# A change to a kernel

A Trainium2 kernel in raw Bass. Each change is traced through the code before it is run; then its result is given, and at the end why.

## The kernel

This version passes the check below. Parts that the changes do not touch are left out, as marked.

~~~python
from contextlib import ExitStack
import concourse.bass as bass
from concourse import mybir
ALU = mybir.AluOpType
ACT = mybir.ActivationFunctionType
AX = mybir.AxisListType
F32 = mybir.dt.float32
F32R = mybir.dt.float32r
F16 = mybir.dt.float16
BF16 = mybir.dt.bfloat16
I32 = mybir.dt.int32
U32 = mybir.dt.uint32
P = 128
CH = 512
def make_identity(nc, pool, ident, zeroed, done):
    nc.gpsimd.memset(ident[:], 0.0).then_inc(zeroed, 1)
    pool.wait_ge(zeroed, 1)
# ... lines 18 to 26 stand in the diff
        sb = lambda n, s, d: ctx.enter_context(nc.sbuf_tensor(n, s, d))
        sem = lambda n: ctx.enter_context(nc.semaphore(n))
        wv_raw = sb("wv_raw", [P, H * E], F32)
        wv_hi = sb("wv_hi", [P, H * E], F32R)
        wv_lo = sb("wv_lo", [P, H * E], F32R)
# ... lines 32 to 38 stand in the diff
        v_ready, vhi_done, vlo_done = sem("v_ready"), sem("vhi_done"), sem("vlo_done")
        bias_added = sem("bias_added")
        block = ctx.enter_context(nc.Block())
# ... lines 42 to 51 stand in the diff
            nc.gpsimd.memset(V[:, :, :, E:E + 1], 1.0).then_inc(ones_ready, 1)
            pool.wait_ge(ones_ready, 1)
        @block.scalar
        def _(act):
            act.dma_start(wv_raw[:].rearrange("d (h e) -> d h e", e=E), wv.rearrange("h d e -> d h e")).then_inc(wv_in, 16)
            act.dma_start(bp_row[:], bp.rearrange("(o n) -> o n", o=1).broadcast_to((P, P))).then_inc(bp_in, 16)
            act.wait_ge(wv_in, 16)
            nc.scalar.copy(wv_hi[:], wv_raw[:]).then_inc(wvhi_ready, 1)
            for g in range(T // 4):
                act.wait_ge(turned, g + 1)
                nc.scalar.copy(xhi[:, g * CH:(g + 1) * CH], ps_t[g % 2][:]).then_inc(xhi_ready, 1)
# ... lines 63 to 69 stand in the diff
            dve.wait_ge(wvhi_ready, 1)
            nc.vector.tensor_tensor(wv_lo[:], wv_raw[:], wv_hi[:].bitcast(F32), ALU.subtract).then_inc(wvlo_ready, 1)
            for g in range(T // 4):
                dve.wait_ge(xhi_ready, g + 1)
                nc.vector.tensor_tensor(xlo[:, g * CH:(g + 1) * CH], ps_t[g % 2][:],
                                        xhi[:, g * CH:(g + 1) * CH].bitcast(F32), ALU.subtract).then_inc(xlo_ready, 1)
# ... lines 76 to 84 stand in the diff
            dve.wait_ge(bias_added, 1)
        @block.tensor
        def _(pe):
            pe.wait_ge(x_in, 16)
            pe.wait_ge(ident_ready, 1)
            for g in range(T // 4):
                if g >= 2:
                    pe.wait_ge(xlo_ready, g - 1)
                for j in range(4):
                    last = nc.tensor.transpose(ps_t[g % 2][:, j * P:(j + 1) * P], X[:, 4 * g + j, :], ident[:])
                last.then_inc(turned, 1)
            pe.wait_ge(wvlo_ready, 1)
            for n in range(T * H // HB):
                t, hb = n // (H // HB), n % (H // HB)
                if hb == 0:
                    pe.wait_ge(xlo_ready, t // 4 + 1)
                if n >= 4:
                    pe.wait_ge(vlo_done, n - 3)
                out, ws = ps_v[n % 4][:], slice(hb * CH, (hb + 1) * CH)
                xs = slice(t * P, (t + 1) * P)
                nc.tensor.matmul(out, xlo[:, xs], wv_hi[:, ws], start=True, stop=False)
# ... lines 106 to 114 stand in the diff
    PAIRS_ALL = PAIRS * persist["B"]
    UNITS = N // P
    SCALE = float(E) ** -0.5
    DEN = E
    MAX_IN = [[0, 0, 0, 0, 1, 1, 2, 2], [1, 1, 2, 1, 1, 2, 1, 1]]
    MAX_N = 2 * UNITS
    PV_TO = [0, 4, 9, 14, 18, 23, 28, 32]
    GROUP_AT = {3: 0, 5: 1, 7: 2}
    POOL_UNITS = (0, 2, 4, 6)
    OT_AT, Y_AT = 3, 5
    Q0_AT, Q1_AT, K0_AT, K1_AT = 2, 4, 6, 7
    NPU = len(POOL_UNITS)
    NDU = UNITS - NPU
    with ExitStack() as ctx:
        sb = lambda n, s, d: ctx.enter_context(nc.sbuf_tensor(n, s, d))
        ps = lambda n: ctx.enter_context(nc.psum_tensor(n, [P, CH], F32))
        sem = lambda n: ctx.enter_context(nc.semaphore(n))
        probs = sb("probs", [P, 2, UNITS, CH], F32)
        probs_lo = sb("probs_lo", [P, 2, UNITS, CH], F16)
        ka = [sb(f"ka{i}", [P, N], F32R) for i in range(2)]
        kb = [sb(f"kb{i}", [P, N], F32R) for i in range(2)]
        qa = [sb(f"qa{i}", [P, N], F32R) for i in range(2)]
        qb = [sb(f"qb{i}", [P, N], F32R) for i in range(2)]
# ... lines 138 to 149 stand in the diff
        bank_s = [ps(f"bank_s{i}") for i in range(2)]
        bank_m = [ps(f"bank_m{i}") for i in range(2)]
        bank_o = [ps(f"bank_o{i}") for i in range(2)]
        bank_x = [ps(f"bank_x{i}") for i in range(2)]
        ones_ready = sem("kb_ones_ready")
        staged = sem("weights_staged")
        x_filled = [sem(f"bank_x{i}_filled") for i in range(2)]
# ... lines 157 to 162 stand in the diff
        s_filled, exp_done = sem("scores_ready"), sem("exp_done")
        lo_dve, lo_pool = sem("probs_lo_by_vector"), sem("probs_lo_by_gpsimd")
        pv_done, rden_ready, o_taken, o_added = sem("pv_done"), sem("rden_ready"), sem("o_taken"), sem("o_added")
        y_added = sem("y_added")
        raw_in = sem("weights_raw_in")
        zeros, zeros_ready = sb("zeros", [P, P], F32), sem("zeros_ready")
        wstep = sem("weights_hi_staged")
        block = ctx.enter_context(nc.Block())
        HEAD_DMAS = 16 * 6
        def over_steps(eng, step, before, after):
            before()
            step(0, 0, first=True)
            step(0, 1, first=True)
            with eng.Fori(0, PAIRS_ALL - 1) as i:
                step(i, 2)
                step(i, 3)
                step(i + 1, 0)
                step(i + 1, 1)
            step(PAIRS_ALL - 1, 2, last=True)
            step(PAIRS_ALL - 1, 3, last=True)
            after()
        x0_base = lambda i: 4 * i - 2
        x1_base = lambda i: 4 * i + 2
        @block.sync
        def _(sp):
            value = lambda v: v if isinstance(v, int) else sp.snap(v)
            def load_head(h, i, used_up=0):
                parts, used_up = value(4 * i + 4), value(used_up)
                if not (isinstance(used_up, int) and used_up == 0):
                    sp.wait_ge(s_filled, used_up)
                sp.wait_ge(lo_made, parts)
                rows = slice(h * E, (h + 1) * E)
                f = lambda a: a.bitcast(F32)
                for dst, src in ((ka[h][0:E, :], t_hi["k"]), (qa[h][0:E, :], t_hi["q"]), (qa[h][E:P, :], t_hi["q"]),
                                 (ka[h][E:P, :], t_lo["k"]), (kb[h][0:E, :], t_hi["k"]), (qb[h][0:E, :], t_lo["q"])):
                    sp.dma_start(f(dst), f(src[rows, :])).then_inc(head_in[h], 16)
            def load_row(h, c, n):
                sp.wait_ge(c_ready, n + 1)
                dst = qb[h][E:E + 1, c * CH:(c + 1) * CH].bitcast(F32).rearrange("o (p t) -> o p t", t=4)
                sp.dma_start(dst, negmax[:, 2 * h + c, :].bitcast(F32)).then_inc(row_in[2 * h + c], 16)
            def load_weights(i):
                first_head = value((i % PAIRS) * 2)
                if not (isinstance(i, int) and i == 0):
                    sp.wait_ge(staged, i)
# ... lines 207 to 228 stand in the diff
        @block.tensor
        def _(pe):
            def project(which, c, i, bank, use):
                pe.wait_ge(staged, i + 1)
                if not (isinstance(use, int) and use == 0):
                    pe.wait_ge(x_taken[bank], use)
                col = ((i // PAIRS) % persist["B"]) * N + c * CH
                out, xs = bank_x[bank][:], bass.ds(col, CH)
                nc.tensor.matmul(out, w_lo[which][:], xhi[:, xs], start=True, stop=False)
                nc.tensor.matmul(out, w_hi[which][:], xlo[:, xs], start=False, stop=False)
                nc.tensor.matmul(out, w_hi[which][:], xhi[:, xs], start=False, stop=True).then_inc(x_filled[bank], 1)
            def max_scores(h, j, n):
                if not (isinstance(n, int) and n < 2):
                    pe.wait_ge(m_reduced, n - 1)
                qt, half = j // 2, j % 2
                qs = qa[h][:, (qt // 4) * CH:(qt // 4 + 1) * CH].rearrange("d (p t) -> d t p", t=4)[:, qt % 4, :]
# ... lines 245 to 269 stand in the diff
                    else:
                        last.then_inc(pv_done, 1)
            def turn_o(i, c, use):
                pe.wait_ge(o_added, 4 * i + c + 3)
                pe.wait_ge(x_taken[0], use)
                for t in range(4):
                    last = nc.tensor.transpose(bank_x[0][:, t * P:(t + 1) * P], o_pair[:, c, t, :], ident[:])
                last.then_inc(x_filled[0], 1)
# ... lines 278 to 287 stand in the diff
                    project(w, c, 0, bank, use)
                pe.wait_ge(head_in[0], HEAD_DMAS)
                for j in range(MAX_N):
                    max_scores(0, j, j)
            def step(i, s, first=False, last=False):
                h, c = s // 2, s % 2
                j = sum(MAX_IN[0]) if c else 0
                for u in range(UNITS):
                    n = 32 * i + 8 * s + u
                    if u == 0:
                        pe.wait_ge(row_in[s], 16 * (i + 1))
                        if s == 0 and first:
                            pe.wait_ge(ones_ready, 1)
                    if not (first and s == 0 and u < 2):
                        pe.wait_ge(exp_done, n - 1)
                    ks, qs = slice(u * P, (u + 1) * P), slice(c * CH, (c + 1) * CH)
                    nc.tensor.matmul(bank_s[u % 2][:], kb[h][0:E + 1, ks], qb[h][0:E + 1, qs], start=True, stop=False)
                    nc.tensor.matmul(bank_s[u % 2][:], ka[h][:, ks], qa[h][:, qs], start=False, stop=True).then_inc(s_filled, 1)
                    if not (last and h == 1):
                        for _ in range(MAX_IN[c][u]):
                            if j == 0:
                                pe.wait_ge(head_in[1 - h], HEAD_DMAS * (i + 1 + h))
                            max_scores(1 - h, j, MAX_N * (2 * i + h + 1) + j)
                            j += 1
                    if not (first and s == 0):
                        pi, psn = (i, s - 1) if s else (i - 1, 3)
                        times_v(pi, psn, PV_TO[u - 1] if u else 0, PV_TO[u])
                    if s == 0:
                        if u == Q0_AT:
                            project("q", 0, i + 1, 1, 3 if first else x1_base(i))
                        if u == Q1_AT:
                            project("q", 1, i + 1, 1, 4 if first else x1_base(i) + 1)
                        if u == K0_AT:
                            project("k", 0, i + 1, 0, 1 if first else x0_base(i) + 2)
                        if u == K1_AT:
                            project("k", 1, i + 1, 1, 5 if first else x1_base(i) + 2)
                    if not first and s < 2:
# ... lines 325 to 327 left out
                        if u == Y_AT:
                            if s == 0:
                                times_wp(i - 1, 0, 0, b0 + 1, b0 + 1)
                            else:
                                times_wp(i - 1, 1, 1, x1_base(i) + 3, b0 + 1)
            def after():
                i = PAIRS_ALL
                times_v(i - 1, 3, 0, 4 * UNITS)
# ... lines 336 to 338 left out
                times_wp(i - 1, 1, 1, x1_base(i), x0_base(i) + 3)
            over_steps(pe, step, before, after)
        @block.scalar
        def _(act):
            def take_part(which, c, bank, filled, n):
                act.wait_ge(x_filled[bank], filled)
                cs = slice(c * CH, (c + 1) * CH)
                if not (isinstance(n, int) and n < 2):
                    act.wait_ge(lo_made, n - 1)
                nc.scalar.copy(full[:, c, :], bank_x[bank][:])
                nc.scalar.copy(t_hi[which][:, cs], bank_x[bank][:]).then_inc(x_taken[bank], 1)
            def take_o(i, s, qt):
                act.wait_ge(rden_ready, 16 * i + 4 * s + qt + 1)
                src = bank_o[qt % 2][:]
                out = o_parts[:, s % 2, qt, :]
                nc.scalar.activation(out[:, 0:E], src[:, 0:E], ACT.Copy, scale=rden[:, qt:qt + 1])
                nc.scalar.activation(out[:, E:P], src[:, E + 1:P + 1], ACT.Copy, scale=rden[:, qt:qt + 1]).then_inc(o_taken, 1)
            def take_turned(filled):
                act.wait_ge(x_filled[0], filled)
                nc.scalar.copy(o_turned[:], bank_x[0][:]).then_inc(x_taken[0], 1)
# ... lines 359 to 361 left out
            def step(i, s, first=False, last=False):
                c = s % 2
                for u in range(UNITS):
# ... lines 365 to 367 left out
                    if u == 0:
                        if not (first and s < 2):
                            bi, bs = (i, s - 2) if s >= 2 else (i - 1, s + 2)
                            take_o(bi, bs, 3)
                    if u in GROUP_AT and not (first and s == 0):
                        bi, bs = (i, s - 1) if s else (i - 1, 3)
                        if u == 3 and not first:
                            act.wait_ge(o_added, 4 * i + (1 if s == 2 else s - 2))
                        take_o(bi, bs, GROUP_AT[u])
                    if s == 0:
                        at = {Q0_AT + 1: ("q", 0, 1, 0, 3), Q1_AT + 1: ("q", 1, 1, 1, 4), K0_AT: ("k", 0, 0, 2, 1), K1_AT: ("k", 1, 1, 2, 5)}
                        if u in at:
                            w, ch, bank, k, use0 = at[u]
# ... lines 381 to 383 left out
                            use = use0 if first else (x0_base(i) if bank == 0 else x1_base(i)) + k
                            order = list(at).index(u)
                            take_part(w, ch, bank, use + 1, 4 * (i + 1) + order)
                    if not first and s < 2 and u == OT_AT + 1:
# ... lines 388 to 398 left out
        def _(dve):
            def reduce(j, n):
                dve.wait_ge(m_filled, n + 1)
                nc.vector.tensor_reduce(maxes[:, j // 2, j % 2:j % 2 + 1], bank_m[j % 2][:], AX.X, ALU.max).then_inc(m_reduced, 1)
            def negate(h, c, j0, n, rows):
                dve.wait_ge(m_reduced, j0)
                if not (isinstance(rows, int) and rows < 4):
                    dve.wait_ge(row_in[2 * h + c], n)
                nc.vector.tensor_reduce(negmax[:, 2 * h + c, :], maxes[:, 4 * c:4 * c + 4, :], AX.X, ALU.max,
                                        negate=True).then_inc(c_ready, 1)
            def invert(i, s, qt):
                dve.wait_ge(pv_done, 16 * i + 4 * s + qt + 1)
                nc.vector.reciprocal(rden[:, qt:qt + 1], bank_o[qt % 2][:, DEN:DEN + 1]).then_inc(rden_ready, 1)
            def add_y(i, c, bank, filled):
                dve.wait_ge(x_filled[bank], filled)
                x_flat = X[:].rearrange("p t d -> p (t d)")
                at = ((i // PAIRS) * TB + 4 * c) * P
                xs = x_flat[:, bass.ds(at, CH)]
                nc.vector.tensor_tensor(xs, xs, bank_x[bank][:], ALU.add).then_inc(x_taken[bank], 1)
            def before():
                for h in range(2):
                    last = nc.vector.memset(kb[h][E:E + 1, :].bitcast(F32), 1.0)
                last.then_inc(ones_ready, 1)
# ... lines 422 to 425 left out
            def step(i, s, first=False, last=False):
                h, c = s // 2, s % 2
                j = sum(MAX_IN[0]) if c else 0
                for u in range(UNITS):
                    if not (last and h == 1):
                        for _ in range(MAX_IN[c][u]):
# ... lines 432 to 434 left out
                            if j == MAX_N // 2 or j == MAX_N:
                                negate(1 - h, j // MAX_N, base + j, 16 * (i + h), 0 if first else 4)
                    if u not in POOL_UNITS:
# ... lines 438 to 440 left out
                        hi = p.bitcast(BF16).rearrange("p (q two) -> p q two", two=2)[:, :, 1]
                        nc.vector.tensor_tensor(probs_lo[:, c, u, :], p, hi, ALU.subtract).then_inc(lo_dve, 1)
                    if u == 0 and not (first and s < 2):
                        bi, bs = (i, s - 2) if s >= 2 else (i - 1, s + 2)
                        invert(bi, bs, 3)
                    if u in GROUP_AT and not (first and s == 0):
                        bi, bs = (i, s - 1) if s else (i - 1, 3)
                        invert(bi, bs, GROUP_AT[u])
                    if not first and s < 2 and u == Y_AT + 1:
                        if s == 0:
                            add_y(i - 1, 0, 0, x0_base(i) + 2)
                        else:
                            add_y(i - 1, 1, 1, x1_base(i) + 4)
            def after():
# ... lines 455 to 459 left out
                add_y(i - 1, 1, 1, x1_base(i) + 1)
                dve.wait_ge(x_taken[1], x1_base(i) + 1)
            over_steps(dve, step, before, after)
        @block.gpsimd
        def _(pool):
            def stage(i):
# ... lines 466 to 470 left out
                for w in "qk":
                    last = nc.gpsimd.tensor_tensor(w_lo[w][:], w_raw[w][:], w_hi[w][:].bitcast(F32), ALU.subtract)
                last.then_inc(staged, 1)
            def make_lo(which, c, bank, taken):
                pool.wait_ge(x_taken[bank], taken)
                cs = slice(c * CH, (c + 1) * CH)
                nc.gpsimd.tensor_tensor(t_lo[which][:, cs], full[:, c, :], t_hi[which][:, cs].bitcast(F32),
                                        ALU.subtract).then_inc(lo_made, 1)
            def add_o(i, s):
                pool.wait_ge(o_taken, 16 * i + 4 * s + 4)
                h, c = s // 2, s % 2
                nc.gpsimd.tensor_tensor(o_pair[:, c, :, h * E:(h + 1) * E], o_parts[:, c, :, 0:E], o_parts[:, c, :, E:P],
# ... lines 483 to 490 left out
            def step(i, s, first=False, last=False):
                c = s % 2
                for u in range(UNITS):
                    if u in POOL_UNITS:
# ... lines 495 to 497 left out
                        hi = p.bitcast(BF16).rearrange("p (q two) -> p q two", two=2)[:, :, 1]
                        nc.gpsimd.tensor_tensor(probs_lo[:, c, u, :], p, hi, ALU.subtract).then_inc(lo_pool, 1)
                    if u == 1 and not (first and s < 2):
                        bi, bs = (i, s - 2) if s >= 2 else (i - 1, s + 2)
                        add_o(bi, bs)
                    if s == 0:
                        at = {Q0_AT: ("q", 0, 1, 0, 3), Q1_AT: ("q", 1, 1, 1, 4), K0_AT: ("k", 0, 0, 2, 1), K1_AT: ("k", 1, 1, 2, 5)}
                        if u in at:
                            w, ch, bank, k, use0 = at[u]
                            use = use0 if first else (x0_base(i) if bank == 0 else x1_base(i)) + k
                            make_lo(w, ch, bank, use + 1)
                    if s == 1 and u == UNITS - 1:
                        pool.wait_ge(x_filled[1], 6 if first else x1_base(i) + 3)
# ... lines 511 to 516 left out
class Normaliser:
    def __init__(self, nc, ctx, name, eps):
        sb = lambda n, s: ctx.enter_context(nc.sbuf_tensor(f"{name}_{n}", s, F32))
        sem = lambda n: ctx.enter_context(nc.semaphore(f"{name}_{n}"))
# ... lines 521 to 529 left out
    def moments_of(self, dve, src, n):
        if n:
            dve.wait_ge(self.done, n)
        for j in range(4):
            last = self.nc.vector.bn_stats(self.stats[:, j, :], src[:, j, :])
# ... lines 535 to 544 left out
    def apply(self, dve, src, dst, n):
# ... lines 546 to 548 left out
        for j in range(4):
            last = self.nc.vector.tensor_scalar(dst[:, j, :], src[:, j, :], self.mv[:, j, 0:1], self.rstd[:, j:j + 1],
                                                ALU.subtract, ALU.mult)
        last.then_inc(self.done, 1)
def quantised_ffn(nc, a, persist):
    X, ident = persist["X"], persist["ident"]
    T = X.shape[1]
    CHUNKS = T // 4
    F = a["L0_ffn_fc1_q"].shape[1]
    NF = F // P
    with ExitStack() as ctx:
        sb = lambda n, s, d=F32: ctx.enter_context(nc.sbuf_tensor(n, s, d))
        ps = lambda n: ctx.enter_context(nc.psum_tensor(n, [P, CH], F32))
        sem = lambda n: ctx.enter_context(nc.semaphore(n))
# ... lines 563 to 596 left out
        def _(pe):
            pe.wait_ge(row_in, 48)
            nc.tensor.transpose(bank_b[:, 0:NF], b1_rows[:], ident[0:NF, 0:NF])
            nc.tensor.transpose(bank_b[:, NF:NF + 2], affine_rows[:], ident[0:2, 0:2]).then_inc(cols_turned, 1)
            def turn(c):
# ... lines 602 to 604 left out
                for j in range(4):
                    last = nc.tensor.transpose(bank_t[c % 2][:, j * P:(j + 1) * P], h[:, c % 2, j, :], ident[:])
# ... lines 607 to 630 left out
        def _(act):
            act.wait_ge(cols_turned, 1)
            nc.scalar.copy(b1[:], bank_b[:, 0:NF])
            nc.scalar.copy(affine[:], bank_b[:, NF:NF + 2]).then_inc(cols_ready, 1)
# ... lines 635 to 655 left out
        def _(dve):
            for ln in (first_ln, inner_ln, last_ln):
                ln.start(dve)
            for c in range(CHUNKS):
                x = chunk(X, c)
# ... lines 661 to 677 left out
            for c in range(CHUNKS):
                x = chunk(X, c)
# ... lines 680 to 683 left out
            for c in range(CHUNKS):
                x = chunk(X, c)
# ... lines 686 to 689 left out
def attend_once(nc, a, persist):
    X, ident, B = persist["X"], persist["ident"], persist["B"]
    T = X.shape[1]
    TB = T // B
    N = TB * P
# ... lines 695 to 697 left out
    VW = 2 * P + 2
    STEPS = B * HALVES
    with ExitStack() as ctx:
        sb = lambda n, s, d=F32: ctx.enter_context(nc.sbuf_tensor(n, s, d))
        ps = lambda n: ctx.enter_context(nc.psum_tensor(n, [P, CH], F32))
        sem = lambda n: ctx.enter_context(nc.semaphore(n))
# ... lines 704 to 707 left out
        V = sb("v1_parts", [P, T, VW], F16)
        ones, row = sb("ones_row", [1, P], F32R), sb("negmax_row", [1, S], F32R)
        maxes, negmax = sb("maxes1", [P, T, HALVES]), sb("negmax1", [P, T], F32R)
        probs = sb("probs1", [P, 2, TB, CH])
        probs_lo = sb("probs1_lo", [P, 2, TB, CH], F16)
# ... lines 713 to 719 left out
        w_in, w_turned, w_ready = sem("w1_in"), sem("w1_turned"), sem("w1t_ready")
        a_filled, xt_ready = sem("bank_a_filled"), sem("xt_ready")
        parted, parts_taken = sem("parts_hi_ready"), sem("parts_lo_ready")
        ones_ready = sem("ones1_ready")
        m_filled, m_reduced, c_ready, row_in = sem("max1_scores"), sem("max1_reduced"), sem("negmax1_ready"), sem("negmax1_in")
        exp_done, lo_done, pv_done = sem("exp1_done"), sem("probs1_lo_done"), sem("pv1_done")
# ... lines 726 to 730 left out
        Y0 = S0 + STEPS * TB
        queries = lambda t, c: t[:, c * CH:(c + 1) * CH].rearrange("d (p t) -> d t p", t=4)
        @block.sync
        def _(sp):
            for n, w in enumerate(("wq", "wk", "wv", "wo")):
                sp.dma_start(w_rows[:, n, :], a["L1_attn_" + w]).then_inc(w_in, 16)
# ... lines 737 to 742 left out
        def _(pe):
# ... lines 744 to 752 left out
            pe.wait_ge(w_in, 64)
            for n in range(4):
                last = nc.tensor.transpose(bank_m[0][:, n * P:(n + 1) * P], w_rows[:, n, :], ident[:])
            last.then_inc(w_turned, 1)
            for c in range(CK):
                b = bank(X0 + c)
                for j in range(4):
                    last = nc.tensor.transpose(b[:, j * P:(j + 1) * P], X[:, 4 * c + j, :], ident[:])
# ... lines 761 to 774 left out
            for n in range(T * HALVES):
                t, half = n // HALVES, n % HALVES
                b, c = t // TB, t // 4
# ... lines 778 to 782 left out
            def scores(step, kt):
                b = step // HALVES
                bk = bank(S0 + TB * step + kt)
                if kt == 0:
                    pe.wait_ge(row_in, 16 * CK)
                ks, qs = slice(b * N + kt * P, b * N + (kt + 1) * P), slice(step * CH, (step + 1) * CH)
                nc.tensor.matmul(bk[:], ones[:], row[:, qs], start=True, stop=False)
                nc.tensor.matmul(bk[:], lo["k"][:, ks], hi["q"][:, qs], start=False, stop=False)
                nc.tensor.matmul(bk[:], hi["k"][:, ks], lo["q"][:, qs], start=False, stop=False)
                nc.tensor.matmul(bk[:], hi["k"][:, ks], hi["q"][:, qs], start=False, stop=True).then_inc(a_filled, 1)
            def times_v(step, qt):
                b = step // HALVES
                if qt == 0:
                    pe.wait_ge(lo_done, TB * (step + 1))
# ... lines 797 to 799 left out
                hi_of = probs[:, step % 2].bitcast(BF16).rearrange("p k (q two) -> p k q two", two=2)
                acc, qs = bank_o[n % 2], slice(qt * P, (qt + 1) * P)
                for kt in range(TB):
                    low = lambda: nc.tensor.matmul(acc[:, 0:P + 1], probs_lo[:, step % 2, kt, qs], V[:, b * TB + kt, 0:P + 1],
                                                   start=False, stop=False, skip_group_check=True)
                    if kt == TB - 1:
                        low()
                    last = nc.tensor.matmul(acc[:, 0:2 * P + 1], hi_of[:, kt, qs, 1], V[:, b * TB + kt, 0:2 * P + 1],
                                            start=(kt == 0), stop=(kt == TB - 1))
                    if kt < TB - 1:
                        low()
                last.then_inc(pv_done, 1)
            for step in range(STEPS + 1):
                for kt in range(TB):
                    if step < STEPS:
                        scores(step, kt)
                    if step and kt % 2:
                        times_v(step - 1, kt // 2)
# ... lines 818 to 825 left out
        def _(act):
            act.wait_ge(w_turned, 1)
            nc.scalar.copy(w_t[:].rearrange("p n e -> p (n e)"), bank_m[0][:]).then_inc(w_ready, 1)
            for c in range(CK):
                act.wait_ge(a_filled, X0 + c + 1)
                nc.scalar.copy(xt[:, c * CH:(c + 1) * CH], bank_a[(X0 + c) % 4][:]).then_inc(xt_ready, 1)
            for n in range(2 * CK):
                w, c = "qk"[n // CK], n % CK
                act.wait_ge(a_filled, Q0 + n + 1)
                nc.scalar.copy(hi[w][:, c * CH:(c + 1) * CH], bank_a[(Q0 + n) % 4][:]).then_inc(parted, 1)
            for c in range(CK):
                act.wait_ge(a_filled, V0 + c + 1)
                nc.scalar.copy(V[:, 4 * c:4 * c + 4, 0:P], bank_a[(V0 + c) % 4][:].rearrange("p (t d) -> p t d", d=P)).then_inc(parted, 1)
            for step in range(STEPS + 1):
                for kt in range(TB):
                    if step < STEPS:
                        n = TB * step + kt
                        act.wait_ge(a_filled, S0 + n + 1)
                        nc.scalar.activation(probs[:, step % 2, kt, :], bank_a[(S0 + n) % 4][:], ACT.Exp,
                                             scale=INV_SCALE).then_inc(exp_done, 1)
                    if step and kt % 2:
                        g = 4 * (step - 1) + kt // 2
# ... lines 848 to 853 left out
        def _(dve):
            ln.start(dve)
            nc.vector.memset(ones[:].bitcast(F32), 1.0)
            nc.vector.memset(V[:, :, P:P + 1], 1.0).then_inc(ones_ready, 1)
            dve.wait_ge(ones_ready, 1)
            for n in range(2 * CK):
# ... lines 860 to 862 left out
                nc.vector.tensor_tensor(lo[w][:, cs], bank_a[(Q0 + n) % 4][:], hi[w][:, cs].bitcast(F32),
                                        ALU.subtract).then_inc(parts_taken, 1)
            for c in range(CK):
                dve.wait_ge(parted, 2 * CK + c + 1)
                nc.vector.tensor_tensor(V[:, 4 * c:4 * c + 4, P + 1:2 * P + 1], bank_a[(V0 + c) % 4][:].rearrange("p (t d) -> p t d", d=P),
                                        V[:, 4 * c:4 * c + 4, 0:P], ALU.subtract).then_inc(parts_taken, 1)
            for n in range(T * HALVES):
                t, half = n // HALVES, n % HALVES
                dve.wait_ge(m_filled, n + 1)
                nc.vector.tensor_reduce(maxes[:, t, half:half + 1], bank_m[n % 2][:], AX.X, ALU.max).then_inc(m_reduced, 1)
                if n % (4 * HALVES) == 4 * HALVES - 1:
                    c = t // 4
                    dve.wait_ge(m_reduced, n + 1)
                    nc.vector.tensor_reduce(negmax[:, 4 * c:4 * c + 4], maxes[:, 4 * c:4 * c + 4, :], AX.X, ALU.max,
                                            negate=True).then_inc(c_ready, 1)
            for step in range(STEPS + 1):
                for kt in range(TB):
                    if step < STEPS:
                        n = TB * step + kt
                        dve.wait_ge(exp_done, n + 1)
                        p = probs[:, step % 2, kt, :]
                        nc.vector.tensor_tensor(probs_lo[:, step % 2, kt, :], p,
                                                p.bitcast(BF16).rearrange("p (q two) -> p q two", two=2)[:, :, 1],
                                                ALU.subtract).then_inc(lo_done, 1)
                    if step and kt % 2:
                        g = 4 * (step - 1) + kt // 2
                        dve.wait_ge(pv_done, g + 1)
                        nc.vector.reciprocal(rden[:, g % 4:g % 4 + 1], bank_o[g % 2][:, P:P + 1]).then_inc(rden_ready, 1)
                        dve.wait_ge(o_scaled, g + 1)
                        dst = o_new[:].rearrange("p (b d r) -> p b r d", b=B, r=TB)[:, g // TB, g % TB, :]
                        nc.vector.scalar_tensor_tensor(out=dst, in0=bank_o[g % 2][:, P + 1:2 * P + 1], scalar=rden[:, g % 4:g % 4 + 1],
                                                       in1=o_hi[:, g % 2, :], op0=ALU.mult, op1=ALU.add).then_inc(o_taken, 1)
            for c in range(CK):
                x = X[:, 4 * c:4 * c + 4, :]
# ... lines 897 to 902 left out
def mix_experts(nc, a, persist, out):
    X, ident, B = persist["X"], persist["ident"], persist["B"]
    T = X.shape[1]
    CK = T // 4
    S = T * P
    NE, _, F = a["L1_ffn_ew1"].shape
    NF = F // P
    FFNS = NE + 1
    with ExitStack() as ctx:
        sb = lambda n, s, d=F32: ctx.enter_context(nc.sbuf_tensor(n, s, d))
        ps = lambda n: ctx.enter_context(nc.psum_tensor(n, [P, CH], F32))
        sem = lambda n: ctx.enter_context(nc.semaphore(n))
# ... lines 915 to 928 left out
        at = sb("top2_at", [P, T, 2])
        lane_i, lane = sb("lane_i", [P, NE], I32), sb("lane", [P, NE])
        first, second = sb("is_first", [P, T, NE]), sb("is_second", [P, T, NE])
# ... lines 932 to 942 left out
        w_in, w1_hi_ready, w1_lo_ready = sem("expert_in"), sem("expert_hi"), sem("expert_lo")
# ... lines 944 to 955 left out
        def _(sp):
            def load(half, w1_src, w2_src):
                sp.dma_start(w1_raw[:].rearrange("p k f -> p (k f)")[:, bass.ds(half, F)], w1_src).then_inc(w_in, 16)
                sp.dma_start(w2[:].rearrange("p k f o -> p (k f o)")[:, bass.ds(half, F)].rearrange("p (f o) -> p f o", o=P),
                             w2_src).then_inc(w_in, 16)
# ... lines 961 to 967 left out
            sp.wait_ge(w_in, 32)
            load(F, a["L1_ffn_ew1"][0], a["L1_ffn_ew2"][0].rearrange("(f p) o -> p f o", p=P))
            with sp.Fori(1, NE) as e:
                half = ((e + 1) % 2) * F
                sp.wait_ge(y_filled, CK * e)
                load(half, a["L1_ffn_ew1"][bass.ds(e, 1), :, :].rearrange("o d f -> d (o f)"),
                     a["L1_ffn_ew2"][bass.ds(e, 1), :, :].rearrange("o (f p) q -> p (o f) q", p=P))
# ... lines 975 to 983 left out
        def _(pe):
            pe.wait_ge(small_in, 96)
            nc.tensor.transpose(bank_c[0][:, 0:FFNS * NF], b1_rows[:], ident[0:FFNS * NF, 0:FFNS * NF])
            nc.tensor.transpose(bank_c[0][:, P:P + NE], r_rows[:], ident[0:NE, 0:NE])
            nc.tensor.transpose(bank_c[0][:, 2 * P:2 * P + 1], nw_row[:], ident[0:1, 0:1]).then_inc(small_turned, 1)
            for c in range(CK):
                pe.wait_ge(scaled, c + 1)
                for j in range(4):
                    last = nc.tensor.transpose(bank_h[c][:, j * P:(j + 1) * P], n_tok[:, 4 * c + j, :], ident[:])
# ... lines 993 to 997 left out
            def first_product(n, c):
                if c == 0:
                    pe.wait_ge(w1_lo_ready, n + 1)
                for f in range(NF):
                    k = NF * CK * n + NF * c + f
                    if isinstance(n, int) and n == 0 and c == 0:
# ... lines 1004 to 1010 left out
            def second_product(n, c):
                k = CK * n + c
                pe.wait_ge(h_done, NF * (k + 1))
                if not (isinstance(n, int) and n == 0 and c < 2):
                    pe.wait_ge(y_added, k - 1)
                w = w2[:].rearrange("p k f o -> p (k f o)")
                for j in range(4):
                    for f in range(NF):
                        last = nc.tensor.matmul(bank_y[c % 2][:, j * P:(j + 1) * P], h[:, c % 2, f, j * P:(j + 1) * P],
                                                w[:, bass.ds((n % 2) * F + f * P, P)], start=(f == 0), stop=(f == NF - 1))
# ... lines 1021 to 1026 left out
            for c in range(CK):
                if c >= 2:
                    pe.wait_ge(comb_t_ready, c - 1)
                for j in range(4):
                    last = nc.tensor.transpose(bank_c[c % 2][0:NE, j * P:(j + 1) * P], comb_e[:, 4 * c + j, :], ident[:])
# ... lines 1032 to 1048 left out
        def _(act):
# ... lines 1050 to 1053 left out
            nc.scalar.copy(b1[:], bank_c[0][:, 0:FFNS * NF])
            nc.scalar.copy(r_t[:], bank_c[0][:, P:P + NE])
            nc.scalar.copy(nw[:], bank_c[0][:, 2 * P:2 * P + 1]).then_inc(small_ready, 1)
            act.wait_ge(small_ready, 1)
            for c in range(CK):
# ... lines 1059 to 1062 left out
                nc.scalar.copy(nt_hi[:, cs], nt[:, cs]).then_inc(hi_ready, 1)
            def split_weights(n):
                act.wait_ge(w_in, 32 * n + 32)
                if not (isinstance(n, int) and n == 0):
                    act.wait_ge(h_done, NF * CK * n)
                src = w1_raw[:].rearrange("p k f -> p (k f)")[:, bass.ds((n % 2) * F, F)]
                nc.scalar.copy(w1_hi[:], src).then_inc(w1_hi_ready, 1)
                nc.scalar.copy(b1_now[:], b1[:, bass.ds(NF * n, NF)]).then_inc(b1_ready, 1)
                act.wait_ge(b1_ready, n + 1)
            def rectify(n, c):
                for f in range(NF):
                    k = NF * CK * n + NF * c + f
                    act.wait_ge(h_filled, k + 1)
                    if f == 0 and not (isinstance(n, int) and n == 0 and c < 2):
# ... lines 1077 to 1085 left out
            for c in range(CK):
                act.wait_ge(comb_turned, c + 1)
                nc.scalar.copy(comb_t[:, c * CH:(c + 1) * CH], bank_c[c % 2][0:NE, :]).then_inc(comb_t_ready, 1)
# ... lines 1089 to 1095 left out
        def _(dve):
            ln.start(dve)
            nc.vector.memset(tiny[:], 1e-8).then_inc(eps_ready, 1)
            for t in range(T):
                nc.vector.tensor_tensor_reduce(out=n_tok[:, t, :], in0=X[:, t, :], in1=X[:, t, :], scale=1.0, scalar=0.0,
# ... lines 1101 to 1104 left out
            for c in range(CK):
                for j in range(4):
                    t = 4 * c + j
                    last = nc.vector.tensor_scalar(n_tok[:, t, :], X[:, t, :], rroot[:, t:t + 1], None, ALU.mult)
                last.then_inc(scaled, 1)
            for c in range(CK):
                cs = slice(c * CH, (c + 1) * CH)
                dve.wait_ge(hi_ready, c + 1)
                nc.vector.tensor_tensor(nt_lo[:, cs], nt[:, cs], nt_hi[:, cs].bitcast(F32), ALU.subtract).then_inc(lo_ready, 1)
            def split_weights(n):
                dve.wait_ge(w1_hi_ready, n + 1)
                src = w1_raw[:].rearrange("p k f -> p (k f)")[:, bass.ds((n % 2) * F, F)]
                nc.vector.tensor_tensor(w1_lo[:], src, w1_hi[:].bitcast(F32), ALU.subtract).then_inc(w1_lo_ready, 1)
            def add_output(n, c):
                k = CK * n + c
                dve.wait_ge(y_filled, k + 1)
                if isinstance(n, int) and n == 0:
                    x = X[:, 4 * c:4 * c + 4, :]
# ... lines 1123 to 1125 left out
                if c < CK - 1 or not isinstance(n, int):
                    dve.wait_ge(y_added, k - CK + 1)
                for j in range(4):
                    t = 4 * c + j
                    last = nc.vector.scalar_tensor_tensor(out=X[:, t, :], in0=bank_y[c % 2][:, j * P:(j + 1) * P],
                                                          scalar=g[:, bass.ds(n * T + t, 1)], in1=X[:, t, :],
# ... lines 1132 to 1150 left out
            then(nc.vector.tensor_copy(at[:], top_at[:, :, 0:2]))
            then(nc.vector.tensor_copy(lane[:], lane_i[:]))
            then(nc.vector.tensor_tensor(first[:], wide(lane[:].unsqueeze(1)), wide(at[:, :, 0:1]), ALU.is_equal))
            then(nc.vector.tensor_tensor(second[:], wide(lane[:].unsqueeze(1)), wide(at[:, :, 1:2]), ALU.is_equal))
            then(nc.vector.tensor_tensor(first[:], first[:], second[:], ALU.add))
            then(nc.vector.tensor_tensor(first[:], first[:], prob[:], ALU.mult))
# ... lines 1157 to 1159 left out
            then(nc.vector.tensor_tensor(comb_e[:], first[:], wide(share[:].unsqueeze(2)), ALU.mult))
            then(nc.vector.memset(comb[:, 0, :], 1.0))
            then(nc.vector.tensor_copy(comb[:, 1:FFNS, :].rearrange("p e t -> p t e"), comb_e[:]))
            nc.vector.tensor_tensor(X[:], X[:], shared_b2[:].unsqueeze(1).broadcast_to((P, T, P)), ALU.add).then_inc(comb_ready, 1)
# ... lines 1164 to 1166 left out
            for c in range(CK):
                x = X[:, 4 * c:4 * c + 4, :]
# ... lines 1169 to 1176 left out
                for c in range(CK - 1):
                    add_output(n, c)
            add_output(FFNS - 1, CK - 1)
            dve.wait_ge(y_added, CK * FFNS)
            for c in range(CK):
                x = X[:, 4 * c:4 * c + 4, :]
                ln.moments_of(dve, x, c)
                ln.apply(dve, x, y[:, 4 * c:4 * c + 4, :], c)
def store_x(nc, persist, out):
    with ExitStack() as ctx:
        stored = ctx.enter_context(nc.semaphore("stored"))
        block = ctx.enter_context(nc.Block())
        @block.sync
        def _(sp):
            sp.dma_start(out.rearrange("b (t p) d -> p (b t) d", p=P), persist["X"][:]).then_inc(stored, 16)
            sp.wait_ge(stored, 16)
def build(nc, a, out, stop=0):
    B, S, D = a["L0_attn_query"].shape
    H, _, E = a["L0_attn_Wq"].shape
    T = B * S // P
    with ExitStack() as ctx:
        sb = lambda n, s, d: ctx.enter_context(nc.sbuf_tensor(n, s, d))
        persist = {"B": B, "Wq": a["L0_attn_Wq"], "Wk": a["L0_attn_Wk"], "Wp": a["L0_attn_Wp"],
                   "X": sb("x_tokens", [P, T, D], F32), "ident": sb("ident", [P, P], F32)}
# ... lines 1201 to 1208 stand in the diff
            return store_x(nc, persist, out)
        quantised_ffn(nc, a, persist)
        if stop == 2:
            return store_x(nc, persist, out)
        attend_once(nc, a, persist)
        if stop == 3:
            return store_x(nc, persist, out)
        mix_experts(nc, a, persist, out)
_INS = ['L0_attn_query',
        'L0_attn_Wq',
        'L0_attn_Wk',
        'L0_attn_Wv',
        'L0_attn_Wp',
        'L0_attn_bp',
        'L0_ffn_ln_gamma',
        'L0_ffn_ln_beta',
        'L0_ffn_fc1_q',
        'L0_ffn_fc1_scales',
        'L0_ffn_fc1_bias',
        'L0_ffn_fc2_q',
        'L0_ffn_fc2_scales',
        'L0_ffn_fc2_bias',
        'L1_attn_wq',
        'L1_attn_wk',
# ... lines 1233 to 1244 left out
_OUTS = [((2, 1024, 128), "float32")]
def kernel(**inputs):
# ... lines 1247 to 1252 left out
    for name in _INS:
        a = _np.ascontiguousarray(inputs[name])
        arrays[f"in_{name}_dram"] = a
        args[name] = nc.dram_tensor(f"in_{name}_dram", a.shape, _mybir.dt.from_np(a.dtype), kind="ExternalInput").ap()
    shape, dtype = _OUTS[0]
    out = nc.dram_tensor("out_0_dram", shape, _mybir.dt.from_np(_np.dtype(dtype)), kind="ExternalOutput").ap()
# ... lines 1259 to 1261 left out
~~~

## The check

Each version is built for the chip and then run in the instruction-level simulator with its race detector on. The run must end, and the outputs must be finite and agree with the reference within bounds. A version can fail by a data race, a semaphore race, a deadlock, NaN or inf, wrong values, a read of memory that it has not written, or a refusal by the build. The simulator fills memory that was never written with NaN and refuses most reads of bytes that still belong to an earlier tile.

## Change 1, to the kernel above

~~~diff
--- before.py
+++ after.py
@@ -18,9 +18,9 @@
     nc.gpsimd.affine_select(out=ident[:], in_=ident[:], compare_op=ALU.not_equal, fill=1.0, base=0,
                             pattern=[[-1, P]], channel_multiplier=1).then_inc(done, 1)
 def project_values(nc, x, wv, bp, persist):
-    X, xhi, xlo, V, ident, wp = (persist[k] for k in ("X", "xhi", "xlo", "V", "ident", "wp"))
+    X, xhi, xlo, V, ident = (persist[k] for k in ("X", "xhi", "xlo", "V", "ident"))
     T = X.shape[1]
-    H = V.shape[2]
+    H = V.shape[1]
     E = P // 2
     HB = CH // E
     with ExitStack() as ctx:
@@ -32,7 +32,7 @@
         bp_row = sb("bp_row", [P, P], F32)
         ps_t = [ctx.enter_context(nc.psum_tensor(f"ps_t{i}", [P, CH], F32)) for i in range(2)]
         ps_v = [ctx.enter_context(nc.psum_tensor(f"ps_v{i}", [P, CH], F32)) for i in range(4)]
-        x_in, wv_in, bp_in, w_in = sem("x_in"), sem("wv_in"), sem("bp_in"), sem("w_in")
+        x_in, wv_in, bp_in = sem("x_in"), sem("wv_in"), sem("bp_in")
         zeroed, ident_ready, ones_ready = sem("ident_zeroed"), sem("ident_ready"), sem("v_ones_ready")
         turned, xhi_ready, xlo_ready = sem("x_turned"), sem("xhi_ready"), sem("xlo_ready")
         wvhi_ready, wvlo_ready = sem("wvhi_ready"), sem("wvlo_ready")
@@ -42,10 +42,6 @@
         @block.sync
         def _(sp):
             sp.dma_start(X[:], x.rearrange("b (t p) d -> p (b t) d", p=P)).then_inc(x_in, 16)
-            src = persist["Wp"].rearrange("(e p two) o -> two e p o", two=2, p=H // 2)
-            for two in range(2):
-                sp.dma_start(wp[two * E:(two + 1) * E, :, :], src[two]).then_inc(w_in, 16)
-            sp.wait_ge(w_in, 32)
         @block.gpsimd
         def _(pool):
             make_identity(nc, pool, ident, zeroed, ident_ready)
@@ -63,7 +59,7 @@
             for n in range(T * H // HB):
                 t, hb = n // (H // HB), n % (H // HB)
                 act.wait_ge(v_ready, n + 1)
-                nc.scalar.copy(V[:, t, hb * HB:(hb + 1) * HB, 0:E],
+                nc.scalar.copy(V[:, hb * HB:(hb + 1) * HB, t, 0:E],
                                ps_v[n % 4][:].rearrange("p (h e) -> p h e", e=E)).then_inc(vhi_done, 1)
         @block.vector
         def _(dve):
@@ -76,9 +72,9 @@
             for n in range(T * H // HB):
                 t, hb = n // (H // HB), n % (H // HB)
                 dve.wait_ge(vhi_done, n + 1)
-                nc.vector.tensor_tensor(V[:, t, hb * HB:(hb + 1) * HB, E + 1:2 * E + 1],
+                nc.vector.tensor_tensor(V[:, hb * HB:(hb + 1) * HB, t, E + 1:2 * E + 1],
                                         ps_v[n % 4][:].rearrange("p (h e) -> p h e", e=E),
-                                        V[:, t, hb * HB:(hb + 1) * HB, 0:E], ALU.subtract).then_inc(vlo_done, 1)
+                                        V[:, hb * HB:(hb + 1) * HB, t, 0:E], ALU.subtract).then_inc(vlo_done, 1)
             dve.wait_ge(bp_in, 16)
             dve.wait_ge(turned, T // 4)
             nc.vector.tensor_tensor(X[:], X[:], bp_row[:].unsqueeze(1).broadcast_to((P, T, P)), ALU.add).then_inc(bias_added, 1)
@@ -106,9 +102,9 @@
                 nc.tensor.matmul(out, xhi[:, xs], wv_lo[:, ws], start=False, stop=False)
                 nc.tensor.matmul(out, xhi[:, xs], wv_hi[:, ws], start=False, stop=True).then_inc(v_ready, 1)
 def attend_heads(nc, persist):
-    X, xhi, xlo, V, ident, wp = (persist[k] for k in ("X", "xhi", "xlo", "V", "ident", "wp"))
+    X, xhi, xlo, V, ident = (persist[k] for k in ("X", "xhi", "xlo", "V", "ident"))
     E = P // 2
-    T, H, VW = X.shape[1], V.shape[2], V.shape[3]
+    T, H, VW = X.shape[1], V.shape[1], V.shape[3]
     PAIRS = H // 2
     TB = T // persist["B"]
     N = TB * P
@@ -138,12 +134,14 @@
         t_hi = {w: sb(f"t{w}_hi", [P, N], F32R) for w in "qk"}
         t_lo = {w: sb(f"t{w}_lo", [P, N], F32R) for w in "qk"}
         full = sb("full", [P, 2, CH], F32)
+        v_now = [sb(f"v_now{i}", [P, UNITS, VW], F16) for i in range(2)]
         w_raw = {w: sb(f"w{w}_raw", [P, P], F32) for w in "qk"}
         w_hi = {w: sb(f"w{w}_hi", [P, P], F32R) for w in "qk"}
         w_lo = {w: sb(f"w{w}_lo", [P, P], F32R) for w in "qk"}
         o_parts = sb("o_parts", [P, 2, 4, P], F32)
         o_pair = sb("o_pair", [P, 2, 4, P], F32)
         o_turned = sb("o_turned", [P, CH], F32)
+        wp_pair = sb("wp_pair", [P, P], F32)
         rden = sb("rden", [P, 4], F32)
         maxes = sb("maxes", [P, UNITS, 2], F32)
         negmax = sb("negmax", [P, 4, 4], F32R)
@@ -157,6 +155,8 @@
         x_taken = [sem(f"bank_x{i}_taken") for i in range(2)]
         lo_made = sem("qk_lo_ready")
         head_in = [sem(f"head{i}_in") for i in range(2)]
+        v_in = [sem(f"v_now{i}_in") for i in range(2)]
+        wp_in = sem("wp_pair_in")
         row_in = [sem(f"negmax_row{i}_in") for i in range(4)]
         m_filled, m_reduced = sem("max_scores_ready"), sem("max_reduced")
         c_ready = sem("negmax_ready")
@@ -207,22 +207,41 @@
                 for w in "qk":
                     src = persist["W" + w][bass.ds(first_head, 2), :, :].rearrange("h d e -> d h e")
                     sp.dma_start(w_raw[w][:].rearrange("d (h e) -> d h e", e=E), src).then_inc(raw_in, 16)
+            def load_v(h, i, used_up=0):
+                at = (((i % PAIRS) * 2 + h) * T + (i // PAIRS) * TB) * VW
+                if not (isinstance(used_up, int) and used_up == 0):
+                    sp.wait_ge(pv_done, used_up)
+                src = V[:].rearrange("p h t v -> p (h t v)")[:, bass.ds(at, UNITS * VW)]
+                sp.dma_start(v_now[h][:].rearrange("p t v -> p (t v)"), src).then_inc(v_in[h], 16)
+            def load_wp(i, first):
+                head = value((i % PAIRS) * 2)
+                if not first:
+                    sp.wait_ge(x_taken[1], x1_base(i) + 4)
+                rows_of = persist["Wp"].rearrange("(e h) o -> h e o", h=H)
+                src = rows_of[bass.ds(head, 2), :, :]
+                sp.dma_start(wp_pair[0:E, :], src[0]).then_inc(wp_in, 16)
+                sp.dma_start(wp_pair[E:P, :], src[1]).then_inc(wp_in, 16)
             def before():
                 load_weights(0)
                 load_weights(1)
                 load_head(0, 0)
                 load_row(0, 0, 0)
                 load_row(0, 1, 1)
+                load_v(0, 0)
             def step(i, s, first=False, last=False):
                 if s == 0:
                     load_head(1, i, 0 if first else 32 * i)
                     load_weights(i + 2)
                 if s == 1:
+                    load_v(1, i, 0 if first else 16 * i)
                     load_row(1, 0, 4 * i + 2)
                     load_row(1, 1, 4 * i + 3)
-                if s == 2 and not last:
-                    load_head(0, i + 1, 32 * i + 16)
+                if s == 2:
+                    if not last:
+                        load_head(0, i + 1, 32 * i + 16)
+                    load_wp(i, first)
                 if s == 3 and not last:
+                    load_v(0, i + 1, 16 * i + 8)
                     load_row(0, 0, 4 * i + 4)
                     load_row(0, 1, 4 * i + 5)
             over_steps(sp, step, before, lambda: None)
@@ -245,25 +264,24 @@
                 nc.tensor.matmul(bank_m[j % 2][:], qs, ka[h][:, half * CH:(half + 1) * CH],
                                  start=True, stop=True).then_inc(m_filled, 1)
             def times_v(i, s, done, upto):
-                tile0 = (i // PAIRS) * TB
-                head = (i % PAIRS) * 2 + s // 2
+                v = v_now[s // 2]
                 hi_of = probs[:, s % 2].bitcast(BF16).rearrange("p k (q two) -> p k q two", two=2)
                 for n in range(done, upto):
                     qt, kt = n // UNITS, n % UNITS
                     if n == 0:
                         pe.wait_ge(lo_dve, NDU * (4 * i + s + 1))
                         pe.wait_ge(lo_pool, NPU * (4 * i + s + 1))
+                        if s % 2 == 0:
+                            pe.wait_ge(v_in[s // 2], 16 * (i + 1))
                     if kt == 0 and not (isinstance(i, int) and i == 0 and s == 0 and qt < 2):
                         pe.wait_ge(o_taken, 16 * i + 4 * s + qt - 1)
                     qs = slice(qt * P, (qt + 1) * P)
-                    v = V[:].rearrange("p t h v -> p (t h v)")
-                    at = (tile0 + kt) * (H * VW) + head * VW
                     acc = bank_o[qt % 2]
-                    low = lambda: nc.tensor.matmul(acc[:, 0:E + 1], probs_lo[:, s % 2, kt, qs], v[:, bass.ds(at, E + 1)],
+                    low = lambda: nc.tensor.matmul(acc[:, 0:E + 1], probs_lo[:, s % 2, kt, qs], v[:, kt, 0:E + 1],
                                                    start=False, stop=False, skip_group_check=True)
                     if kt == UNITS - 1:
                         low()
-                    last = nc.tensor.matmul(acc[:, 0:2 * E + 1], hi_of[:, kt, qs, 1], v[:, bass.ds(at, 2 * E + 1)],
+                    last = nc.tensor.matmul(acc[:, 0:2 * E + 1], hi_of[:, kt, qs, 1], v[:, kt, 0:2 * E + 1],
                                             start=(kt == 0), stop=(kt == UNITS - 1))
                     if kt < UNITS - 1:
                         low()
@@ -278,10 +296,10 @@
             def times_wp(i, c, bank, use, turned):
                 pe.wait_ge(x_taken[0], turned)
                 pe.wait_ge(x_taken[bank], use)
-                w = wp[:].rearrange("p m o -> p (m o)")
+                pe.wait_ge(wp_in, 32 * (i + 1))
                 for t in range(4):
                     last = nc.tensor.matmul(bank_x[bank][:, t * P:(t + 1) * P], o_turned[:, t * P:(t + 1) * P],
-                                            w[:, bass.ds((i % PAIRS) * P, P)], start=True, stop=True)
+                                            wp_pair[:], start=True, stop=True)
                 last.then_inc(x_filled[bank], 1)
             def before():
                 for n, (w, c, bank, use) in enumerate((("q", 0, 1, 0), ("q", 1, 1, 1), ("k", 0, 0, 0), ("k", 1, 1, 2))):
@@ -1201,8 +1219,7 @@
         with ExitStack() as layer0:
             sb0 = lambda n, s, d: layer0.enter_context(nc.sbuf_tensor(n, s, d))
             persist.update(xhi=sb0("xhi", [P, B * S], F32R), xlo=sb0("xlo", [P, B * S], F32R),
-                           V=sb0("v_parts", [P, T, H, 2 * E + 2], F16),
-                           wp=sb0("wp", [P, H // 2, P], F32))
+                           V=sb0("v_parts", [P, H, T, 2 * E + 2], F16))
             project_values(nc, a["L0_attn_query"], a["L0_attn_Wv"], a["L0_attn_bp"], persist)
             attend_heads(nc, persist)
         if stop == 1:
~~~

### Trace

1. Hunks in order.
- `project_values` head: drops `wp`; `H = V.shape[1]`.
- Semaphore `w_in` is removed.
- SP block: the two `wp` DMAs and `sp.wait_ge(w_in, 32)` are removed.
- ACT copy and DVE subtract index V as `[:, heads, t, cols]`.
- `attend_heads` head: drops `wp`; H from dim 1.
- New SBUF `v_now[0..1]` `[P, UNITS, VW]` F16 and `wp_pair` `[P, P]` F32.
- New semaphores `v_in[0..1]`, `wp_in`.
- SP gains `load_v` (SBUF to SBUF DMA, V to `v_now[h]`) and `load_wp` (DRAM to `wp_pair`), called in `before` and at s = 1, 2, 3.
- `times_v` reads `v_now[s // 2]` and waits on `v_in`.
- `times_wp` reads `wp_pair` and waits on `wp_in`.
- `build`: V becomes `[P, H, T, 2E+2]`; `wp` is gone.

2. Shapes. The output is (2, 1024, 128): B = 2, T = 16, TB = 8, N = 1024, UNITS = 8, E = 64, VW = 130, HB = 8. H is not printed. `memset(V[:, :, :, E:E + 1], 1.0)` covers both middle dims in either layout. The copy target `V[:, hb*8:(hb+1)*8, t, 0:E]` is [P, 8, 64] with head step T·VW = 2080 elements, matching `"p (h e) -> p h e"`. That step is far below the 32768 limit. Space grows by 2·8·130·2 = 4160 bytes plus 512, and `wp` frees (H/2)·512 bytes; the total cannot be formed from the printed lines.

3. Removed block. `w_in` guarded only `wp`. The X load keeps `x_in`, which PE waits on. No other wait is lost.

4. Who writes the bytes that `load_v` reads? The source is `V[...][:, bass.ds(at, UNITS * VW)]`, a contiguous run of 8·130 = 1040 elements. In each 130-wide row:
- columns 0:64 come from `nc.scalar.copy(V[..., 0:E])`;
- column 64 comes from the memset `E:E + 1`;
- columns 65:129 come from `tensor_tensor(V[..., E + 1:2 * E + 1])`;
- column 129 = 2E+1 has no writer.

The block around the memset is visible (diff context `make_identity`, then the memset line), as are the ACT and DVE blocks of `project_values`, and none writes column 129. The old matmuls read `bass.ds(at, E + 1)` and `bass.ds(at, 2 * E + 1)`, columns 0..128, so the pad was never touched. The new DMA reads it 8 times per partition. The first is `load_v(0, 0)` in `before`: at = 0, elements 129, 259, ..., 1039.

5. What follows from that read? The check lists a read of memory that was not written as a failure. V is the first use of those bytes in layer 0, so they are never-written, NaN-filled bytes and not an earlier tile's. If the DMA only carries the NaN, it lands in `v_now[h][:, kt, 129]`, and the matmuls read `v[:, kt, 0:E + 1]` and `v[:, kt, 0:2 * E + 1]`, stopping at column 128. No arithmetic sees it, so no NaN reaches an output. The fault is the read itself: a DMA whose source holds NaN or unwritten elements. Whether a DMA source read is refused is not stated in the printed lines, and the Trainium skill does not say. The read is certain on every schedule.

6. Index of `load_v`. at = ((pair·2 + h)·16 + batch·8)·130 in the `(h t v)` flattening selects head 2·pair+h, tiles batch·8..batch·8+7, the same as the old `tile0 + kt` and `head`. The last call is `load_v(1, PAIRS_ALL-1)`: head H-1, batch 1, ending at H·16·130, exactly the row end. `load_v(0, i + 1)` is skipped at `last`, so i // PAIRS never reaches 2.

7. `v_in` counts. `load_v(0, i)` is the (i+1)-th DMA on `v_in[0]`, giving 16(i+1); `times_v(i, 0)` waits for 16(i+1). The same holds for `v_in[1]` and `times_v(i, 2)`. `times_v(i, 1)` and `(i, 3)` follow on PE behind those waits. Can two DMAs be in flight on one semaphore? `load_v(0, i+1)` waits `pv_done >= 16i + 8`, which comes after PE passed the wait for 16(i+1). Each wait is met by one DMA only.

8. Overwrite of `v_now`. `times_v(i, s)` raises `pv_done` once per qt, reaching 16i + 4s + 4, in line with `invert`'s `16 * i + 4 * s + qt + 1`. `v_now[0]` is last read by `times_v(i, 1)`, ending at 16i + 8: the wait in `load_v(0, i + 1, 16 * i + 8)`. For i = 0 that is 8. `v_now[1]` is last read by `times_v(i-1, 3)`, ending at 16i: the wait in `load_v(1, i, 16 * i)`. For i = 1 that is 16. The Trainium skill, TensorE page, states that matmuls complete in program order, so the last increment covers the earlier ones. A `low()` after the last matmul is excluded at kt = 7.

9. Deadlock on these waits? `pv_done` = 16i is reached in PE step (i, 0) at u = 7, which needs from SP only `row_in[0]` and `load_head(1, i)`, both issued earlier. `pv_done` = 16i + 8 is reached in PE step (i, 2), which needs `row_in[2]`, `head_in[0]` for i+1 and `v_in[0]`, all issued before SP's s = 3. `row_in[0]` for i+1 is issued afterwards and is first needed in step (i+1, 0). No cycle forms.

10. `wp_pair`. `rows_of[h, e]` is row e·H + h; the old split `(e p two)` gave row e·H + 2p + two, with partitions two·E + e. The values agree. `load_wp(i)` issues two DMAs, and `times_wp(i, ...)` waits 32(i+1), the full count of both. Overwrite: `load_wp(i)` waits `x_taken[1] >= x1_base(i) + 4`. For i = 1 that is 10. `times_wp(0, 1, 1, 9, ..)` starts at `x_taken[1]` = 9 and fills to 10; `add_y(0, 1, 1, 10)` waits `x_filled[1] >= 10` and raises `x_taken[1]` to 10. So both readers `times_wp(0, 0)` and `times_wp(0, 1)` are complete. That happens in step (1, 1), which needs nothing SP issues after s = 2. In the last step, `load_wp(PAIRS_ALL-1, False)` waits likewise and serves `after`. `first` is true only at s = 0, 1, so `load_wp(0, False)` waits `x_taken[1] >= 6`: bank 1 is used three times in `before` and three times in step (0, 0), giving 6 after `take_part` with `use + 1` = 6. The wait is met.

11. Operand legality. The DMAs are plain F16 to F16 and F32 to F32 on SP, with no cast and no PSUM. `at` goes to `bass.ds` as an expression, not through `value`; the SP block of `mix_experts` shows `bass.ds(half, F)` on an SBUF side with a loop expression, and partitions come from dim 0 only. `src[0]` after `bass.ds(head, 2)` gives [64, 128] with contiguous 512-byte rows. No printed rule is broken; SP register use cannot be counted from the code.

12. Weighing. Semaphore counts, overwrites, indices and values all close on quoted lines. One defect remains, certain on every schedule and met at the very first `load_v(0, 0)`: the DMA reads column 129 of V, which nothing writes. It cannot reach an output as NaN, so the alternatives are a stop at that read or a pass. The forecast is a failure at the read of never-written memory.

Verdict before the run: it reads memory that it has not written, or goes out of bounds (chance of passing: 40 in 100).

### Result

The version read memory that it had not written, or went out of bounds.

~~~text
RuntimeError: Attempt to read data for sbuf tensor v_parts (id: 10) accessed memory that's partially uninitialized
~~~

## Trying a fix

Step 4 found the fault. Tensor `v_parts` (id 10) is `V`, and the partly uninitialized access is the 1040-element run of `load_v`, which includes unwritten column `2 * E + 1`. The repair writes that column once in `project_values`, which keeps the contiguous DMA intact.

~~~diff
--- before.py
+++ after.py
@@ -47,5 +47,6 @@
             make_identity(nc, pool, ident, zeroed, ident_ready)
             nc.gpsimd.memset(V[:, :, :, E:E + 1], 1.0).then_inc(ones_ready, 1)
-            pool.wait_ge(ones_ready, 1)
+            nc.gpsimd.memset(V[:, :, :, 2 * E + 1:2 * E + 2], 0.0).then_inc(ones_ready, 1)
+            pool.wait_ge(ones_ready, 2)
         @block.scalar
         def _(act):
~~~

Columns 0 to 129 of every `V` row then have a writer before `attend_heads` starts, so `load_v` reads only written bytes. The new memset touches no column that the copy, the subtract or the other memset writes, and `ones_ready` is waited on only by Pool, now for both increments. No space is added. The remaining risk is a fault in the later `v_in` or `wp_in` ordering that the early stop hid; steps 7 to 10 make one unlikely. Chance of passing: 88 in 100.

The patched version passed the check.

The run confirms that the unwritten column was the fault, and the check found no second one, though the patched version was not run on a chip. The patch only quiets the check: the zeros reach `v_now`, and no matmul reads them. It gives up one extra Pool memset with its wait. A narrower source in `load_v`, `0:2 * E + 1` of each row, would be another place to mend; no run tested it.

## Why change 1 failed

The deciding rule comes from the message: the simulator refuses a DMA read of partially uninitialized SBUF bytes, even where the copied value is never used. Before the change the same gap was protected, because the matmuls read `V` directly and stopped at `bass.ds(at, 2 * E + 1)`. By the code only the checker objects: the stale column would land in `v_now`, whose matmul reads stop at `0:2 * E + 1` (not run on a chip).

The trace in hindsight. The forecast of a failure was right, and step 4 decided it. The result settles the doubt of step 5: the simulator refuses such a read rather than carrying NaN along.

Step 9 has a false word. PE step (i, 0) does not need "only" `row_in[0]` and `load_head(1, i)` from SP before u = 7: `times_wp(i - 1, 0, 0, b0 + 1, b0 + 1)` at u = 5 also waits for `wp_in` at 32 * i. SP issues that `load_wp(i - 1)` earlier, in its step (i - 1, 2). From u = 2 on, `project` for i + 1 also waits for `staged` at i + 2, and so rests on `load_weights(i + 1)`, which SP issues in `before` or in its step (i - 1, 0). The conclusion of step 9 stands.

The patched version leaves the waits of steps 7 to 10 and the operands of step 11 unchanged, and the check found no race, deadlock or build refusal there.

Steps 2, 8, 9 and 10 rested partly on what is not printed: the value of H, and parts of `before`, `step` and `after` on the compute engines.

To carry over. When a change replaces narrow reads of a padded SBUF tensor with a whole-row or flattened DMA copy, list the writer of every column in the copied range, pad columns included.
